# A change to a kernel

A Trainium2 kernel in raw Bass. Each change is traced through the code before it is run; then its result is given, and at the end why.

## The inputs

From the reference program:

~~~python
kernel_name = 'mk_seq_postln_d2_jaxref_r4_d88a14'
~~~

The reference program's inputs, by name, type and shape:

~~~text
L0_attn_x: float32 [4, 2048, 256]
L0_attn_Wq: float32 [256, 256]
L0_attn_bq: float32 [256]
L0_attn_Wk: float32 [256, 256]
L0_attn_bk: float32 [256]
L0_attn_Wv: float32 [256, 256]
L0_attn_bv: float32 [256]
L0_attn_Wo: float32 [256, 256]
L0_attn_bo: float32 [256]
L0_attn_orf: float32 [64, 16]
L0_ffn_w_gate: float32 [704, 256]
L0_ffn_w_up: float32 [704, 256]
L0_ffn_w_down: float32 [256, 704]
L1_attn_wq: float32 [256, 256]
L1_attn_wk_a: float32 [64, 256]
L1_attn_wk_b: float32 [256, 64]
L1_attn_wv_a: float32 [64, 256]
L1_attn_wv_b: float32 [256, 64]
L1_attn_wo: float32 [256, 256]
L1_ffn_w_router: float32 [256, 8]
L1_ffn_wi: float32 [8, 256, 1024]
L1_ffn_wo: float32 [8, 1024, 256]
~~~

## The kernel

This version passes the check below. Parts that the changes do not touch are left out, as marked.

~~~python
from collections import Counter
from contextlib import ExitStack
from itertools import chain
import numpy as np
import concourse.bass as bass
from concourse import mybir
F32 = mybir.dt.float32
BF16 = mybir.dt.bfloat16
I32 = mybir.dt.int32
U32 = mybir.dt.uint32
ALU = mybir.AluOpType
ACT = mybir.ActivationFunctionType
AX = mybir.AxisListType.X
P = 128
NT = 64
D = 256
# ... lines 17 to 20 left out
SLOTS = 1280
BIG = 16385.0
CAP = 160
# ... lines 24 to 65 left out
def prep_order(b):
    for c in range(4):
        for k in range(2):
            yield [("pt", b, c, k)]
        yield ([("pl", *divmod(4 * b + c + 1, 4))] if b and 4 * b + c + 1 < 16 else []) + [("pa", b, c)]
# ... lines 71 to 78 left out
def finish_order(b, quarters):
    for q4 in quarters:
# ... lines 81 to 84 left out
        for j in range(4):
            yield [("fo", T0 + j)]
# ... lines 87 to 92 left out
def route_order(g):
    if g == 0:
        yield [("r0", g)]
    for s in ("r1", "r2", "r3"):
# ... lines 97 to 99 left out
        yield [("r5", g, k)]
    for s in ("r6", "r7", "r8"):
        yield [(s, g)]
    for k in range(2):
        yield [("r9", g, k)]
    yield [("r10", g)]
def inverse_order(g):
    for j in range(9):
# ... lines 108 to 135 stand in the diff
    while streams:
        for s in list(streams):
            units = next(s, None)
            if units is None:
                streams.remove(s)
            else:
                plan += units
def woven(plan, *streams):
    at = [0.0] * len(streams)
    while True:
# ... lines 146 to 150 left out
        elif k == 0:
            return
def make_plan():
    plan, prepared, ready, rows, bg = [], set(), set(), set(), []
    moe = chain(route_order(0), inverse_order(0))
    groups = [divmod(n, 4) for n in range(16)]
# ... lines 157 to 166 left out
    def maxima():
        pend, carry, age = [], [], 0
        for n in range(16):
            for qc in range(4):
                for i in range(4):
                    for q in range(4):
                        for h in range(2):
                            age += 1
                            if age in (4, 8) and pend:
                                carry.append(pend.pop(0))
                            yield carry + [("M", n, qc, i, q, h), ("MR", n, qc, i, q, h)]
                            carry = []
                    if qc == 3 and n < 15:
                        while groups[n + 1][0] not in prepared:
                            background()
                        carry.append(("fm", n + 1, i))
# ... lines 183 to 328 left out
class Once:
    def __init__(self, eng):
        self.eng, self.seen = eng, {}
    def wait_ge(self, sem, value):
        if self.seen.get(sem.name, 0) < value:
            self.eng.wait_ge(sem, value)
            self.seen[sem.name] = value
A_STAGES = ("S", "R1", "pt", "pa", "px", "pp", "pv")
D_STAGES = ("M", "fo", "r6", "r8", "im")
def program(nc, t, ctx):
    plan = make_plan()
    at, a_no, d_no = {}, {}, {}
    before = {s: {} for s in ("num", "o", "wt")}
# ... lines 342 to 344 left out
        at[step] = times[step[0]]
# ... lines 346 to 351 left out
    def sem(name):
        return ctx.enter_context(nc.semaphore(name))
# ... lines 354 to 356 left out
    bank = lambda i, n=1: ps[:, 512 * i:512 * (i + n)]
# ... lines 358 to 366 left out
    top = [0]
    def take(name, shape, dt=F32):
        n = int(np.prod(shape[1:]))
        words = n if dt in (F32, I32, U32) else (n + 1) // 2
        with ExitStack() as place:
            if top[0]:
                place.enter_context(nc.sbuf_tensor(f"below_{name}", [P, top[0]], F32))
            v = place.enter_context(nc.sbuf_tensor(name, shape, dt))
        top[0] += (words + 7) // 8 * 8
        assert top[0] <= WORDS, (name, top[0])
        return v[tuple(slice(None) for _ in shape)]
    flat = lambda v: v.rearrange("p a b -> p (a b)")
# ... lines 379 to 382 left out
    top[0] = low_x
    W, wxn, wc = (take(n, [P, 1536]) for n in ("W", "wxn", "wc"))
    wsc, wrs = (take(n, [P, 96]) for n in ("wsc", "wrs"))
    top[0] = mark0
# ... lines 387 to 418 left out
    top[0] = mark0
# ... lines 420 to 449 left out
    mxr_at = top[0]
# ... lines 451 to 456 left out
    top[0] = 0
# ... lines 458 to 460 left out
    low_pb = top[0]
    Pb = [take(f"Pb{i}", [P, 512]) for i in range(8)] + [Pb9]
    aTb = [take(f"aTb{i}", [P, 2, 2048]) for i in range(2)]
    low3 = top[0]
# ... lines 465 to 467 left out
    mx4.append(take("mx41", [P, 16, 2]))
    assert top[0] <= top1, (top[0], top1)
# ... lines 470 to 472 left out
    top[0] = route_at
# ... lines 474 to 488 left out
    gt = [take(f"gt{g}", [P, 2, 10]) for g in range(2)]
    oh_at = top[0]
    tot = take("tot", [P, 512])
    inc = take("inc", [P, 512])
    mvt_at = top[0]
# ... lines 494 to 496 left out
    B_at = top[0]
    mk = take("mk", [P, 2, 32, 8])
    M = take("M", [P, 8, 2, 32], BF16)
    assert top[0] <= stack_at, (top[0], stack_at)
    top[0] = oh_at
    tri = take("tri", [P, 256])
    top[0] = oh_at
    oh = [take("oh0", [P, 8, P])]
    top[0] = hi3
    oh.append(take("oh1", [P, 8, P]))
    top[0] = mvt_at
    mvt = [take(f"mvt{i}", [P, 8, 5, 10]) for i in range(2)]
    top[0] = B_at
    Bk = take("Bk", [P, 64, 10])
# ... lines 511 to 537 stand in the diff
        top[0] = o
        wi.append(take(f"wi_e{e}", [P, 2, 1024]))
        wo.append(take(f"wo_e{e}", [P, 8, 256]))
    eo = [dram(f"eo{g}", (SLOTS + 1, D)) for g in range(2)]
    x1d = dram("x1d", (8192, D))
    x2d = dram("x2d", (8192, D))
    qd = dram("qd", (4, 6, 256, 2048), BF16)
    kd = dram("kd", (4, 6, 256, 2048), BF16)
    vdr = dram("vdr", (4, 16, 4, P, P))
    rd = dram("rd", (4, 512))
    (pe_k, pe_v, pe_kn, pe_phi, pe_kv, pe_kvt, pe_q, pe_nq, pe_pq, pe_den, pe_num, pe_o, pe_wt, pe_tt, pe_up,
     pe_dn, pe_fold, pe_A, pe_D, pe_V, pe_xt, pe_eu, pe_ed) = (sem(n) for n in (
        "pe_k", "pe_v", "pe_kn", "pe_phi", "pe_kv", "pe_kvt", "pe_q", "pe_nq", "pe_pq", "pe_den", "pe_num", "pe_o",
        "pe_wt", "pe_tt", "pe_up", "pe_dn", "pe_fold", "pe_A", "pe_D", "pe_V", "pe_xt", "pe_eu", "pe_ed"))
    (act_k, act_kn, act_phi, act_kvs, act_q, act_nq, act_pq, act_wq, act_wt, act_xa, act_ha, act_tt, act_up, act_norm, act_fold, act_A,
     act_Ob, act_r2, act_xt, act_eu, act_ed) = (sem(n) for n in (
        "act_k", "act_kn", "act_phi", "act_kvs", "act_q", "act_nq", "act_pq", "act_wq", "act_wt", "act_xa", "act_ha", "act_tt", "act_up", "act_norm",
        "act_fold", "act_A", "act_Ob", "act_r2", "act_xt", "act_eu", "act_ed"))
    (dve_setup, dve_v, dve_phi, dve_kvt, dve_nq, dve_rec, dve_at, dve_o, dve_bn, dve_ag, dve_norm,
     dve_wq, dve_qx, dve_qh, dve_rh, dve_up, dve_da, dve_D, dve_mx, dve_den, dve_vst, pool_ones, dve_tri,
     dve_route, dve_r1, dve_rM, dve_slots, dve_mix) = (sem(n) for n in (
        "dve_setup", "dve_v", "dve_phi", "dve_kvt", "dve_nq", "dve_rec", "dve_at", "dve_o",
        "dve_bn", "dve_ag", "dve_norm", "dve_wq", "dve_qx", "dve_qh", "dve_rh", "dve_up", "dve_da", "dve_D", "dve_mx",
        "dve_den", "dve_vst", "pool_ones", "dve_tri", "dve_route", "dve_r1", "dve_rM", "dve_slots", "dve_mix"))
    (pool_setup, pool_res, pool_k2, pool_phi, pool_q, pool_pq, pool_eps, pool_eps1, pool_rstd, pool_shift, pool_wq, pool_qx,
     pool_ps, pool_R2, pool_at) = (sem(n) for n in (
        "pool_setup", "pool_res", "pool_k2", "pool_phi", "pool_q", "pool_pq", "pool_eps",
        "pool_eps1", "pool_rstd", "pool_shift", "pool_wq", "pool_qx", "pool_ps", "pool_R2", "pool_at"))
    (ld_ident, ld_k, ld_v, ld_n, ld_orf, ld_q, ld_o, ld_selq, ld_w, ld_l1, ld_l2, ld_xc, ld_eb, ld_route, ld_rows, ld_at, ld_pk, ld_den) = (
        sem(n) for n in ("ld_ident", "ld_k", "ld_v", "ld_n", "ld_orf", "ld_q", "ld_o", "ld_selq", "ld_w", "ld_l1",
# ... lines 568 to 580 stand in the diff
    a_bank = lambda step: bank(6 if beside_ffn(step) else (a_no[step] - 1) % 3)
    beside_experts = lambda step: d_no[step] > d_no["phase3",]
    d_banks = lambda step: bank((6 + d_no[step] % 2) if beside_experts(step) else 4 + 2 * ((d_no[step] - 1) % 2), 2 if step[0] == "M" else 1)
    stats_at, norm_at, mix_at = {}, {}, {}
    for step in plan:
        if step[0] in ("st0", "st1", "st2", "yp"):
            stats_at[step] = len(stats_at) + 1
        if step[0] in ("ap0", "ap2", "yn"):
            norm_at[step] = len(norm_at) + 1
        if step[0] in ("yw", "yp"):
            mix_at[step] = len(mix_at) + 1
# ... lines 592 to 596 left out
    def tensor_program(eng):
        w = Once(eng)
        def mm(out, a, b, start=True, stop=True, skip=False):
            return eng.matmul(out, a, b, start=start, stop=stop, skip_group_check=skip)
        def tr(out, a, n=P):
            return eng.transpose(out, a, ident[0:n, 0:n])
        def k(C, ht):
            i = C % 2
            w.wait_ge(ld_k, 32)
            w.wait_ge(ld_xk[i], 16 * (C // 2 + 1))
            if ht:
                w.wait_ge(act_k, at["k", C, 0])
            elif C % 4:
                w.wait_ge(act_kn, at["kn", C - 1])
            elif C:
                w.wait_ge(dve_kvt, C // 4)
            mm(bank(0), WT["k"][:, 0, ht * P:(ht + 1) * P], xk[i][:, 0, :], True, False)
            mm(bank(0), WT["k"][:, 1, ht * P:(ht + 1) * P], xk[i][:, 1, :], False, True).then_inc(pe_k, 1)
        def v(C, g):
# ... lines 616 to 621 left out
            for j in (0, 1):
                for k in range(2):
                    d = mm(bank(0)[:, 256 * j:256 * j + 256], xk[i][:, k, (2 * g + j) * P:(2 * g + j + 1) * P], WT["v"][:, k, :], k == 0, k == 1)
# ... lines 625 to 655 left out
        def kvt(b):
# ... lines 657 to 660 left out
            tr(bank(0)[:, P:2 * P], kvS[:, P:2 * P]).then_inc(pe_kvt, 1)
# ... lines 662 to 674 left out
        def q(C, ht):
            i, b4 = C % 2, way_of(C)["banks"][0]
            w.wait_ge(ld_q, 32)
            w.wait_ge(ld_xq[i], 16 * (C // 2 + 1))
# ... lines 679 to 685 left out
            mm(bank(b4), WT["q"][:, 1, ht * P:(ht + 1) * P], xq_[i][:, 1, :], False, True).then_inc(pe_q, 1)
        def nq_(C):
# ... lines 688 to 692 left out
            mm(bank(b4)[0:96, :], nq[:, 1, :], way_of(C)["q2"][:, 1, :], False, True).then_inc(pe_nq, 1)
# ... lines 694 to 835 left out
        def pa(b, c):
# ... lines 837 to 840 left out
            mm(o, wkaT[:, 1, :], x2T[:, 1, :], False, True).then_inc(pe_A, 1)
# ... lines 842 to 859 left out
        def pv(b, c, j):
            w.wait_ge(act_A, a_of("pa", b, c))
            o = for_act("pv", b, c, j)
            mm(o[:, 0:256], lat[64:128, j * P:(j + 1) * P], wvb[64:128, :]).then_inc(pe_A, 1)
        def M_(n, qc, i, q, h):
# ... lines 865 to 870 left out
            d.then_inc(pe_D, 1)
        def R1(n, qc):
            w.wait_ge(dve_mx, at["mx", n, qc])
            o = for_act("R1", n, qc)
            tr(o[0:16, 0:P], mxr).then_inc(pe_A, 1)
        def S(n, st, i):
            s, (qc, kt) = 4 * (n % 2) + i, divmod(st, 16)
            w.wait_ge(ld_qk[n % 2], 144 * (n // 2 + 1))
# ... lines 879 to 881 left out
            mm(o, KS[0:98, s, kt * P:(kt + 1) * P], QS[0:98, s, qc * 512:(qc + 1) * 512]).then_inc(pe_A, 1)
        def V(n, st):
            x = at["V", n, st]
            qc, kt = divmod(st, 16)
            w.wait_ge(act_A, a_of("S", n, st, 3))
            if kt == 0 and at["c1", n, qc] > 1:
                w.wait_ge(act_Ob, at["c1", n, qc] - 1)
            for i in range(4):
                d = mm(bank(3)[32 * i:32 * i + 32, :], VA[n % 2][:, kt, 32 * i:32 * i + 32], Pb[(4 * x - 4 + i) % 9], kt == 0, kt == 15)
            d.then_inc(pe_V, 1)
        def fo(T):
# ... lines 893 to 895 left out
            o = for_dve("fo", T)
            for k in range(2):
                d = mm(o[:, 0:264], aTb[b % 2][:, k, T % 16 * P:(T % 16 + 1) * P], wo1[:, k, :], k == 0, k == 1)
            d.then_inc(pe_D, 1)
        def r6(g):
            w.wait_ge(dve_rM, 2 * g + 2)
            w.wait_ge(dve_tri, 1)
            o = for_dve("r6", g)
            mm(o, trib[:, P:2 * P], M.rearrange("p a b c -> p (a b c)")).then_inc(pe_D, 1)
        def r8(g):
            o = for_dve("r8", g)
            mm(o, trib[:, 0:P], M.rearrange("p a b c -> p (a b c)")).then_inc(pe_D, 1)
        def phase3():
            w.wait_ge(act_Ob, 64)
            w.wait_ge(act_A, a_no["phase3",])
            w.wait_ge(dve_D, d_no["phase3",])
        def im(g, j):
            w.wait_ge(dve_iv, at["iv", g, j])
            o = for_dve("im", g, j)
            for i in range(8):
                d = mm(o[:, 0:50], oh[j % 2][:, i, :], mvt[j % 2][:, i, :, :].rearrange("p a b -> p (a b)"), i == 0, i == 7)
            d.then_inc(pe_D, 1)
        def xt(g, b):
            w.wait_ge(ld_gx, 160 * (g + 1))
            if at["xt", g, b] > 1:
                w.wait_ge(act_xt, at["xt", g, b] - 1)
            for k in range(2):
                d = tr(bank(0)[:, P * k:P * k + P], xr[g][:, b, k * P:(k + 1) * P])
            d.then_inc(pe_xt, 1)
        def eu(g, e, n):
# ... lines 926 to 934 stand in the diff
                    d = mm(o[:, 160 * m:160 * m + 160], wi[e][:, k, f * P:(f + 1) * P], xT[:, k, c:c + 160], k == 0, k == 1)
            d.then_inc(pe_eu, 1)
        def ed(g, e):
# ... lines 938 to 951 stand in the diff
    def scalar_program(eng):
        w = Once(eng)
        def copy(out, a):
            return eng.activation(out, a, ACT.Copy, bias=0.0, scale=1.0)
        def k(C, ht):
            w.wait_ge(pe_k, at["k", C, ht])
            w.wait_ge(ld_k, 32)
            if C > 1:
                w.wait_ge(pe_phi, 4 * (C - 1))
            eng.activation(kT[C % 2][:, ht, :], bank(0), ACT.Identity, bias=bqk["k"][:, ht:ht + 1], scale=1.0).then_inc(act_k, 1)
        def kn(C):
# ... lines 963 to 965 left out
            copy(flat(ns[C % 2]), bank(0)[:, 0:64]).then_inc(act_kn, 1)
# ... lines 967 to 969 left out
        def kvs(b):
            w.wait_ge(pe_kv, 16 * (b + 1))
            w.wait_ge(pe_kvt, b)
            copy(kvS, bank(3)[:, 0:256]).then_inc(act_kvs, 1)
# ... lines 974 to 986 left out
        def wt(m, a):
            w.wait_ge(pe_wt, at["wt", m, a])
            n = 64 if a == 5 else P
            if m == 2:
                d = copy(wdT[0:n, a, :], bank(7)[0:n, 0:256])
            else:
                d = copy((wgT, wuT)[m][:, :, a * P:a * P + n], bank(7)[:, 0:256].rearrange("p (k n) -> p k n", k=2)[:, :, 0:n])
# ... lines 994 to 1001 left out
        def nq_(C):
# ... lines 1003 to 1008 left out
            copy(way_of(C)["stk"][0:96, :], bank(b4)[0:96, :]).then_inc(act_nq, 1)
        def pq(C, ht, g):
# ... lines 1011 to 1018 left out
            eng.activation(flat(way_of(C)["phq"][ht][:, 2 * g:2 * g + 2, :]), bank(b5, 2), ACT.Exp, bias=0.0, scale=1.0).then_inc(act_pq, 1)
        def phase1():
# ... lines 1021 to 1023 left out
            copy(flat(wqR), bank(6)).then_inc(act_fold, 1)
            w.wait_ge(pe_fold, 2)
            copy(wkR[0:64, :], bank(6)[0:64, 0:256]).then_inc(act_fold, 1)
            w.wait_ge(pe_fold, 4)
            copy(wo1[:, :, 256:264], bank(6)[:, 0:16].rearrange("p (a b) -> p a b", a=2)).then_inc(act_fold, 1)
# ... lines 1029 to 1065 left out
        def pt(b, c, k):
# ... lines 1067 to 1069 left out
            copy(x2T[:, k, :], o).then_inc(act_A, 1)
        def pa(b, c):
# ... lines 1072 to 1074 left out
            copy(lat, o).then_inc(act_A, 1)
        def px(b, c):
            o = from_pe("px", b, c)
            T0 = 16 * b + 4 * c
            copy(L[:, T0:T0 + 4, :].rearrange("p a b -> p (a b)"), o[:, 0:32]).then_inc(act_A, 1)
        def pp(b, c, qk, ht):
            w.wait_ge(pool_ps, 4 * (at["ps", b, c, qk] - 1))
            o = from_pe("pp", b, c, qk, ht)
            copy(pres[:, ht, :], o).then_inc(act_A, 1)
        def pv(b, c, j):
            w.wait_ge(dve_vst, 3)
            n, i = divmod(at["pv", b, c, j] - 1, 3)
            w.wait_ge(st_vst[i], 16 * n)
            o = from_pe("pv", b, c, j)
            copy(vst[i][:, :, 0:16], o[:, 0:256].rearrange("p (a b) -> p a b", a=16)).then_inc(act_A, 1)
        def R1(n, qc):
            w.wait_ge(ld_rows, 128 * (at["R1", n, qc] - 1))
            o = from_pe("R1", n, qc)
            copy(mres[0:16, :], o[0:16, 0:P]).then_inc(act_A, 1)
        def S(n, st, i):
            u = at["S", n, st, i]
            o = from_pe("S", n, st, i)
            if u > 9:
                w.wait_ge(pe_V, (u - 10) // 4 + 1)
            eng.activation(Pb[(u - 1) % 9], o, ACT.Exp, bias=0.0, scale=0.25).then_inc(act_A, 1)
        def c1(n, qc):
            w.wait_ge(pe_V, at["V", n, 16 * qc + 15])
            x = at["c1", n, qc]
            w.wait_ge(pool_at, x - 1)
            copy(Ob, bank(3)).then_inc(act_Ob, 1)
        def r2(g):
            w.wait_ge(dve_r1, g + 1)
            eng.activation(pr, tmp, ACT.Exp, bias=0.0, scale=1.0).then_inc(act_r2, 1)
        def xt(g, b):
            x = at["xt", g, b]
            w.wait_ge(pe_V, 1024)
            w.wait_ge(pe_xt, x)
            if b >= 5:
                w.wait_ge(pe_eu, at["eu", g, (P * (b - 4) - 1) // 160, 2])
            elif g:
                w.wait_ge(pe_eu, at["eu", 0, (P * (b + 6) - 1) // 160, 2])
            c = P * (b % 5)
            copy(xT[:, :, c:c + P], bank(0)[:, 0:256].rearrange("p (k t) -> p k t", k=2)).then_inc(act_xt, 1)
        def eu(g, e, n):
            i, fs, x = e % 2, ((0, 3), (3, 6), (6, 8))[n], at["eu", g, e, n]
# ... lines 1120 to 1136 stand in the diff
    def vector_program(eng):
        w = Once(eng)
        wide = lambda v, n, k: v.unsqueeze(2).to_broadcast([P, n, k])
        blk = lambda v: v.rearrange("p (b k) -> p b k", k=16)
        def quant(x, n, sc, rs, xn, own, made):
            eng.tensor_reduce(rs, blk(x), AX, ALU.max, apply_absolute_value=True).then_inc(own, 1)
            w.wait_ge(own, made + 1)
            eng.tensor_scalar(sc, rs, 1.0 / 6.0, 1e-12, ALU.mult, ALU.max).then_inc(own, 1)
# ... lines 1145 to 1147 left out
            eng.tensor_scalar(rs, rs, -(1.0 - 2.0 ** -24), None, ALU.mult).then_inc(own, 1)
            w.wait_ge(own, made + 4)
            eng.tensor_tensor(blk(xn), blk(x), wide(rs, n // 16, 16), ALU.mult).then_inc(own, 1)
# ... lines 1151 to 1160 left out
        def norm_apply(x, of, tiles=4):
            i = (stats_at[of] - 1) % 8
            w.wait_ge(pool_rstd, stats_at[of])
            for j in range(tiles):
                d = eng.tensor_scalar(x[:, j, :], x[:, j, :], mv[:, i, j, 0:1], rstd[:, i, j:j + 1], ALU.subtract, ALU.mult)
            d.then_inc(dve_norm, 1)
        def setup():
            eng.memset(Wblk, 0.0).then_inc(dve_setup, 1)
            w.wait_ge(ld_orf, 128)
            eng.tensor_scalar(Wblk, Wblk, 0.5, None, ALU.mult).then_inc(dve_setup, 1)
# ... lines 1171 to 1178 left out
        def v(C, g):
# ... lines 1180 to 1184 left out
            for j in (0, 1):
                d = eng.tensor_tensor(va[C % 2][:, 2 * g + j, :, 0:16], bank(0)[:, 256 * j:256 * j + 256].rearrange("p (a b) -> p a b", a=16),
                                      bvo["v"].rearrange("p (a b) -> p a b", a=16), ALU.add)
            d.then_inc(dve_v, 1)
        def phi_(n):
# ... lines 1190 to 1194 left out
            eng.tensor_tensor(phi[n % 3].rearrange("p (a b) -> p a b", a=16), bank(1, 2).rearrange("p (a b) -> p a b", a=16),
                              wide(ns[C % 2][:, j, :], 16, 64), ALU.add).then_inc(dve_phi, 1)
# ... lines 1197 to 1219 left out
        def num(C, ht):
# ... lines 1221 to 1229 left out
            eng.tensor_tensor(aT[C % 2][:, ht, :], bank(b4), f["rB"], ALU.mult).then_inc(dve_at, 1)
        def o(C, g):
# ... lines 1232 to 1235 left out
            eng.tensor_tensor(x, bank(bb).rearrange("p (a b) -> p a b", a=2), x, ALU.add).then_inc(dve_o, 1)
# ... lines 1237 to 1257 left out
        def up(T):
# ... lines 1259 to 1263 left out
            eng.tensor_tensor(hh[p % 2][:, 704 * b:704 * b + 704].rearrange("p (a b) -> p a b", a=2),
                              bank(2, 2).rearrange("p (a b) -> p a b", a=2)[:, :, 0:352],
                              sg[b].rearrange("p (a b) -> p a b", a=2), ALU.mult).then_inc(dve_up, 1)
# ... lines 1267 to 1273 left out
        def qb(p):
# ... lines 1275 to 1277 left out
            eng.scalar_tensor_tensor(out=hn[i], in0=hc, scalar=LEAST, in1=hn[i], op0=ALU.max, op1=ALU.add).then_inc(dve_qh, 1)
        def qc(p):
# ... lines 1280 to 1283 left out
            eng.tensor_tensor(blk(hn[i]), blk(hn[i]), wide(hs[i][0], 88, 16), ALU.mult).then_inc(dve_rh, 1)
        def da(T):
            w.wait_ge(pe_dn, T + 1)
            eng.tensor_tensor(X[:, T, :], bank(7)[:, 0:256], X[:, T, :], ALU.add).then_inc(dve_da, 1)
# ... lines 1288 to 1299 left out
        def mx(n, qc):
            w.wait_ge(dve_D, d_of("M", n, qc, 3, 3, 1))
            if at["mx", n, qc] > 1:
                w.wait_ge(pe_A, a_of("R1", *divmod(at["mx", n, qc] - 2, 4)))
            eng.tensor_reduce(mxr, mx4[qc % 2], AX, ALU.max, negate=True).then_inc(dve_mx, 1)
        def from_pe(*step):
            w.wait_ge(pe_D, d_no[step])
# ... lines 1307 to 1311 left out
        def fo(T):
# ... lines 1313 to 1316 left out
            eng.tensor_tensor(L[:, T, :], o[:, 256:264], L[:, T, :], ALU.add).then_inc(dve_D, 1)
        def st2(T0):
            w.wait_ge(dve_D, d_of("fo", T0 + 3))
# ... lines 1320 to 1367 left out
        def r6(g):
            w.wait_ge(dve_tri, 1)
            eng.tensor_copy(tot, from_pe("r6", g)).then_inc(dve_D, 1)
        def r7(g):
            w.wait_ge(dve_D, d_of("r6", g))
# ... lines 1373 to 1375 left out
        def r8(g):
            o = from_pe("r8", g)
            w.wait_ge(dve_route, made[0])
            eng.tensor_tensor(pos, o, inc, ALU.add).then_inc(dve_D, 1)
        def r9(g, k):
            if k == 0:
                w.wait_ge(dve_D, d_of("r8", g))
                chain(eng.tensor_scalar(inc, pos, float(CAP), 1e5, ALU.is_ge, ALU.mult))
                w.wait_ge(dve_route, made[0])
                chain(eng.tensor_tensor(pos, pos, inc, ALU.add))
            w.wait_ge(dve_route, made[0])
            chain(eng.tensor_tensor(tmp, pos.rearrange("p (a k c) -> p a k c", a=8, k=2)[:, :, k, :].rearrange("p e t -> p t e"), iot1, ALU.add))
            w.wait_ge(dve_route, made[0])
            chain(eng.tensor_tensor(tmp, tmp, mk[:, k, :, :], ALU.mult))
            w.wait_ge(dve_route, made[0])
            chain(eng.tensor_reduce(slotf[:, k, :], tmp, AX, ALU.add))
        def r10(g):
# ... lines 1393 to 1403 left out
            eng.scalar_tensor_tensor(out=K5[:, 1, :, 1], in0=val[:, 0, :], scalar=0.0, in1=tid[:, g, :], op0=ALU.is_equal, op1=ALU.mult)
            eng.scalar_tensor_tensor(out=K5[:, 0, :, 2], in0=slotf[:, 1, :], scalar=1.0, in1=val[:, 1, :], op0=ALU.add, op1=ALU.mult)
            eng.tensor_tensor(Bk, ge[:, :, 0:10], ge[:, :, 1:11], ALU.subtract)
            chain(eng.tensor_reduce(pm, ge[:, :, 1:11], AX, ALU.add))
            w.wait_ge(dve_route, made[0])
            chain(eng.scalar_tensor_tensor(out=pm, in0=pm, scalar=-128.0, in1=sf, op0=ALU.mult, op1=ALU.add))
        def iv(g, j):
            w.wait_ge(dve_route, made[0])
            if at["iv", g, j] > 2:
                w.wait_ge(pe_D, d_of("im", *divmod(at["iv", g, j] - 3, 8)))
            ks = slice(8 * j, 8 * j + 8)
            eng.tensor_tensor(oh[j % 2], wide(pm[:, ks], 8, P), iota.unsqueeze(1).to_broadcast([P, 8, P]), ALU.is_equal)
            eng.tensor_tensor(mvt[j % 2], Bk[:, ks, :].unsqueeze(2).to_broadcast([P, 8, 5, 10]),
                              K5.rearrange("p k t c -> p (k t) c")[:, ks, :].unsqueeze(3).to_broadcast([P, 8, 5, 10]), ALU.mult).then_inc(dve_iv, 1)
        def im(g, j):
            o = from_pe("im", g, j)[:, 0:50].rearrange("p (a b) -> p a b", a=5)
            if j:
                w.wait_ge(dve_D, d_of("im", g, j - 1))
                eng.tensor_tensor(acc, o, acc, ALU.add).then_inc(dve_D, 1)
            else:
                eng.tensor_copy(acc, o).then_inc(dve_D, 1)
        def it(g):
            w.wait_ge(dve_D, d_of("im", g, 7))
            eng.tensor_copy(gt[g], acc[:, 3:5, :])
            eng.tensor_scalar(tf[:, 0, :], acc[:, 0, :], -1.0, 0.0, ALU.add, ALU.max)
            chain(eng.tensor_scalar(tz, acc[:, 1:3, :], 0.0, BIG, ALU.is_equal, ALU.mult))
            w.wait_ge(dve_route, made[0])
            chain(eng.scalar_tensor_tensor(out=tf[:, 1:3, :], in0=acc[:, 1:3, :], scalar=-1.0, in1=tz, op0=ALU.add, op1=ALU.add))
            w.wait_ge(dve_route, made[0])
# ... lines 1433 to 1450 stand in the diff
                                             op0=ALU.mult, op1=ALU.add)
            d.then_inc(dve_mix, 1)
            w.wait_ge(dve_mix, mix_at["yp", g, f])
            norm_stats(z, ("yp", g, f), 5)
        def yn(g, f):
            norm_apply(xr[g][:, 5 * f:5 * f + 5, :], ("yp", g, f), 5)
        stages = {"setup": setup, "w0": w0, "wq": wq, "v": v, "phi": phi_, "kvt": kvt, "nq": nq_, "num": num, "o": o, "st0": st0,
                  "ap0": ap0, "phase1": phase1, "qx": qx, "up": up, "qa": qa, "qb": qb, "qc": qc, "da": da, "st1": st1,
                  "phase2b": phase2b, "MR": MR, "mx": mx, "ob": ob, "fo": fo, "st2": st2, "ap2": ap2, "r0": r0, "r1": r1,
                  "r3": r3, "r4": r4, "r5": r5, "r6": r6, "r7": r7, "r8": r8, "r9": r9, "r10": r10, "iv": iv, "im": im, "it": it, "yw": yw, "yp": yp,
                  "yn": yn}
# ... lines 1462 to 1464 left out
    def pool_program(eng):
        w = Once(eng)
        def setup():
# ... lines 1468 to 1471 left out
            eng.tensor_copy(flat(selq[0:96]), flat(phq[0][0:96, 0:2, :])).then_inc(pool_setup, 1)
        def res(C):
# ... lines 1474 to 1476 left out
            eng.tensor_tensor(x, x, bvo["o"].unsqueeze(1).to_broadcast([P, 4, D]), ALU.add).then_inc(pool_res, 1)
        def k(C, ht):
# ... lines 1479 to 1481 left out
            eng.tensor_tensor(k2[C % 2][:, ht, :], x, x, ALU.mult).then_inc(pool_k2, 1)
        def phi_(n):
            w.wait_ge(act_phi, n + 1)
            eng.tensor_scalar(phi[n % 3], phi[n % 3], 1e-6, 0.125, ALU.add, ALU.mult).then_inc(pool_phi, 1)
        def rounded(x, c, sc, own, made):
            eng.tensor_scalar(c, c, LEAST, None, ALU.max).then_inc(own, 1)
            w.wait_ge(own, made + 1)
            eng.tensor_tensor(x, x, c, ALU.add).then_inc(own, 1)
# ... lines 1490 to 1493 left out
            eng.tensor_tensor(x, x, sc.unsqueeze(2).to_broadcast(list(x.shape)), ALU.mult).then_inc(own, 1)
# ... lines 1495 to 1497 left out
        def q(C, ht):
# ... lines 1499 to 1504 left out
            eng.tensor_tensor(way_of(C)["q2"][:, ht, :], x, x, ALU.mult).then_inc(pool_q, 1)
        def pq(C, ht, g):
            x = way_of(C)["phq"][ht][:, 2 * g:2 * g + 2, :]
            w.wait_ge(act_pq, at["pq", C, ht, g])
            eng.tensor_scalar(x, x, 1e-6, 0.125, ALU.add, ALU.mult).then_inc(pool_pq, 1)
        def stats(*step):
# ... lines 1511 to 1515 left out
            eng.tensor_scalar(vpe[:, i, 0:k], mv[:, i, 0:k, 1], EPS_LN, None, ALU.add).then_inc(pool_eps, 1)
            w.wait_ge(pool_eps, n)
            eng.tensor_tensor(rstd[:, i, 0:k], vpe[:, i, 0:k], nhalf[:, 0:k], ALU.pow).then_inc(pool_rstd, 1)
        def oe(n, qc):
            w.wait_ge(act_Ob, at["c1", n, qc])
            w.wait_ge(ld_den, 16 * at["oe", n, qc])
            eng.tensor_tensor(den, Ob, den, ALU.mult).then_inc(pool_at, 1)
        def st0(C):
            stats("st0", C)
        def st1(T0):
            i = (stats_at["st1", T0] - 1) % 8
            stats("st1", T0)
            eng.tensor_scalar(shift[:, i, :], mv[:, i, 0:4, 0], -1.0, None, ALU.mult).then_inc(pool_eps1, 1)
            w.wait_ge(pool_eps1, T0 // 4 + 1)
            w.wait_ge(pool_rstd, stats_at["st1", T0])
            eng.tensor_tensor(shift[:, i, :], shift[:, i, :], rstd[:, i, 0:4], ALU.mult).then_inc(pool_shift, 1)
        def st2(T0):
            stats("st2", T0)
        def yp(g, f):
            stats("yp", g, f)
        def of(T0):
# ... lines 1537 to 1539 left out
            eng.tensor_tensor(c, mv[:, i, 0:4, 1], rstd[:, i, 0:4], ALU.mult).then_inc(pool_of, 1)
            w.wait_ge(pool_of, x + 1)
            eng.tensor_tensor(c, c, rstd[:, i, 0:4], ALU.mult).then_inc(pool_of, 1)
            w.wait_ge(pool_of, x + 2)
            eng.tensor_scalar(c, c, EPS_LN, None, ALU.add).then_inc(pool_of, 1)
            w.wait_ge(pool_of, x + 3)
            eng.tensor_tensor(c, c, nhalf[:, 0:4], ALU.pow).then_inc(pool_of, 1)
            w.wait_ge(pool_of, x + 4)
            w.wait_ge(st_x2, 16 * (T0 // 4 + 1))
            for j in range(4):
                d = eng.tensor_scalar(eb[:, j, :], eb[:, j, :], c[:, j:j + 1], None, ALU.mult)
            d.then_inc(pool_of, 1)
# ... lines 1552 to 1580 left out
            eng.tensor_copy(mrow[0:16, 1, :], mres[0:16, :]).then_inc(pool_R2, 1)
        def gx(g, b):
            w.wait_ge(dve_slots, g + 1)
            w.wait_ge(st_x2, 16 * 8 * (g + 1))
            w.wait_ge(pe_D, d_of("M", 15, 3, 3, 3, 1))
            if g:
                w.wait_ge(ld_at, 64 * 64)
            eng.indirect_dma_start(
                out=xr[g][:, b, :], out_offset=None, in_=x2d[0:4096 * (g + 1), :],
# ... lines 1590 to 1597 stand in the diff
                w.wait_ge(pe_ed, 16)
# ... lines 1599 to 1605 stand in the diff
                    out=y[:, j, :], out_offset=None, in_=eo[g][:, :],
                    in_offset=bass.IndirectOffsetOnAxis(ap=tabs[g][:, 2, 5 * f + j:5 * f + j + 1], axis=0),
                    bounds_check=SLOTS, oob_is_err=False).then_inc(ld_gp[f], 16)
        def ys(g, f):
            w.wait_ge(dve_norm, norm_at["yn", g, f])
            w.wait_ge(st_of, 16 * 8 * (g + 1))
            for b in range(5 * f, 5 * f + 5):
                eng.indirect_dma_start(
                    out=t["out"][:, :], out_offset=bass.IndirectOffsetOnAxis(ap=tabs[g][:, 1, b:b + 1], axis=0),
                    in_=xr[g][:, b, :], in_offset=None, bounds_check=8191, oob_is_err=False).then_inc(st_fin, 16)
        stages = {"setup": setup, "res": res, "k": k, "phi": phi_, "wa": wa, "q": q, "pq": pq, "st0": st0, "st1": st1, "st2": st2,
                  "yp": yp, "of": of, "phase1": phase1, "xa": xa, "phase2": phase2, "ps": ps, "oe": oe, "R2": R2, "gx": gx,
                  "gp": gp, "ys": ys}
# ... lines 1619 to 1621 left out
    def sync_program(eng):
        w = Once(eng)
        load = eng.dma_start
        rows = lambda d, T0: d[P * T0:P * T0 + 512, :].rearrange("(a p) d -> p a d", p=P)
        def fetch(C, buf, s):
            load(flat(buf), t["xT"][C, :, :]).then_inc(s, 16)
        def setup():
            load(ident, t["ident"]).then_inc(ld_ident, 16)
            load(flat(WT["k"]), t["WkT"]).then_inc(ld_k, 16)
            fetch(0, xk[0], ld_xk[0])
            fetch(1, xk[1], ld_xk[1])
            load(bqk["k"], t["bk"]).then_inc(ld_k, 16)
            load(flat(WT["v"]), t["WvT"]).then_inc(ld_v, 16)
            load(bvo["v"], t["bv"]).then_inc(ld_v, 16)
            load(n8, t["n8"]).then_inc(ld_n, 16)
            load(flat(nq), t["nq"]).then_inc(ld_n, 16)
# ... lines 1638 to 1640 left out
            load(flat(WT["q"]), t["WqT"]).then_inc(ld_q, 16)
            load(flat(WT["o"]), t["WoT"]).then_inc(ld_o, 16)
            load(bqk["q"], t["bq"]).then_inc(ld_q, 16)
            load(bvo["o"], t["bo"]).then_inc(ld_o, 16)
            load(flat(phq[0][0:96, 0:2, :]), t["selq"]).then_inc(ld_selq, 16)
            fetch(0, xq_[0], ld_xq[0])
            fetch(1, xq_[1], ld_xq[1])
# ... lines 1648 to 1651 left out
        def w0():
            w.wait_ge(dve_setup, 5)
            for g in range(2):
                load(eo[g][SLOTS:SLOTS + 1, :], W[0:1, 0:256]).then_inc(st_clear, 16)
# ... lines 1656 to 1673 left out
        def phase1():
# ... lines 1675 to 1677 left out
            load(flat(wq1), t["wq1"]).then_inc(ld_l1, 16)
            load(eb[:, 3, 0:128], t["wkb"]).then_inc(ld_l1, 16)
            load(flat(wo1d), t["wo1"]).then_inc(ld_l1, 16)
            load(flat(wkaT), t["wkvaT"]).then_inc(ld_l2, 16)
            load(wvb[64:128, :], t["wvbT"]).then_inc(ld_l2, 16)
            load(wo1[:, :, 0:256], t["wo1T"].rearrange("p (a b) -> p a b", a=2)).then_inc(ld_l2, 16)
            load(flat(wr8), t["wr"]).then_inc(ld_l2, 16)
# ... lines 1685 to 1704 left out
        def fm(n, i):
# ... lines 1706 to 1708 left out
            if n:
                w.wait_ge(pe_D, d_of("M", n - 1, 3, i, 3, 1))
# ... lines 1711 to 1720 left out
        def fetch_group(n, i):
            b, g = divmod(n, 4)
            prepared(w, b)
            if n > 1:
                w.wait_ge(pe_A, a_of("S", n - 2, 63, 3))
                w.wait_ge(pe_V, 64 * (n - 1))
            h, s = 4 * g + i, 4 * (n % 2) + i
            load(QS[0:96, s, :], qd[b, :, 16 * h:16 * h + 16, :]).then_inc(ld_qk[n % 2], 16)
            load(KS[0:96, s, :], kd[b, :, 16 * h:16 * h + 16, :]).then_inc(ld_qk[n % 2], 16)
            if i == 0:
                load(VA[n % 2], vdr[b, :, g].rearrange("k p c -> p k c")).then_inc(ld_qk[n % 2], 16)
# ... lines 1732 to 1746 left out
        def og(n, qc):
            b, g = divmod(n, 4)
            x, r = at["og", n, qc], 64 * (g % 2)
            w.wait_ge(pool_at, x)
            if b > 1:
                w.wait_ge(pe_D, d_of("fo", 16 * (b - 2) + 15))
            for i in range(4):
                load(aTb[b % 2][r + 16 * i:r + 16 * i + 16, g // 2, 512 * qc:512 * qc + 512], den[32 * i:32 * i + 16, :]).then_inc(ld_at, 16)
        def fl(T0):
            if T0:
                w.wait_ge(st_of, 16 * (T0 // 4))
# ... lines 1758 to 1772 left out
        def of(T0):
            w.wait_ge(pool_of, 5 * at["of", T0])
            load(rows(t["out"], T0), eb).then_inc(st_of, 16)
        def we(e):
            if e < 2:
                w.wait_ge(pe_A, a_of("S", 14, 63, 3))
            elif e == 2:
                w.wait_ge(pe_D, d_of("fo", 47))
            elif e == 3:
                w.wait_ge(pe_D, d_of("M", 15, 3, 3, 3, 1))
            elif e == 7:
                w.wait_ge(pe_D, d_of("fo", 63))
            else:
                w.wait_ge(pe_A, a_no["phase3",])
# ... lines 1787 to 1810 stand in the diff
        w.wait_ge(st_of, 16 * 16)
        w.wait_ge(st_fin, 16 * 20)
    block = ctx.enter_context(nc.Block())
    block.tensor(tensor_program)
    block.scalar(scalar_program)
    block.vector(vector_program)
    block.gpsimd(pool_program)
    block.sync(sync_program)
# ... lines 1819 to 1893 left out
~~~

## The check

Each version is built for the chip and then run in the instruction-level simulator with its race detector on. The run must end, and the outputs must be finite and agree with the reference within bounds. A version can fail by a data race, a semaphore race, a deadlock, NaN or inf, wrong values, a read of memory that it has not written, or a refusal by the build. The simulator fills memory that was never written with NaN and refuses most reads of bytes that still belong to an earlier tile. The race detector takes semaphore waits and drains, with what follows from them, as order. Queue order serves between TensorE's matmuls and transposes, except in the row-tile case below; on another engine it does not order a compute instruction's write after an earlier compute instruction's read, whatever the distance. It also counts as data races, when nothing orders them, two engines on one PSUM bank and 32-partition quadrant, reads included; two matmuls from different row tiles of one tiling mode into one bank and quadrant; and two Pool instructions in which different Q7 cores both read or both write the same 16 partitions, the cores being counted from each operand's start partition. A wait on an engine's compute instruction covers its earlier compute instructions. Most reads of SBUF or PSUM bytes last written under another tensor's name are refused, padding included.

## Change 1, to the kernel above

~~~diff
--- before.py
+++ after.py
@@ -108,28 +108,34 @@
         yield ([("iv", g, j)] if j < 8 else []) + ([("im", g, j - 1)] if j else [])
     yield [("it", g)]
 def experts_order(g):
-    yield [("xt", g, 0)]
-    yield [("xt", g, 1)]
+    came = lambda e: range((160 * e + 127) // 128, (160 * (e + 1) + 127) // 128)
+    done = lambda e: range(160 * e // 128, 160 * (e + 1) // 128)
+    def back(e):
+        yield from ([("yt", g, b), ("yw", g, b)] for b in done(e))
+    yield from ([("xt", g, b)] for b in came(0))
     for e in range(8):
-        for n in range(3):
-            yield [("eu", g, e, n)]
+        yield [("eu", g, e, 0)]
+        if e > 1:
+            yield from back(e - 2)
+        yield [("eu", g, e, 1)]
+        yield [("eu", g, e, 2)]
         if e < 7:
-            for b in range((160 * (e + 1) + 127) // 128, (160 * (e + 2) + 127) // 128):
-                yield [("xt", g, b)]
+            yield from ([("xt", g, b)] for b in came(e + 1))
         if e:
             yield [("ed", g, e - 1)]
+    yield from back(6)
     yield [("ed", g, 7)]
+    yield from back(7)
 def final_order(g):
-    yield [("yo", g, 0), ("yo", g, 1)] if g else [("yo", g, 0)]
-    yield [("yw", g, 0), ("gp", g, 0)]
     if g == 0:
-        yield [("yp", g, 0)]
-        yield [("yo", g, 1), ("yn", g, 0), ("ys", g, 0)]
-        yield [("yw", g, 1), ("gp", g, 1)]
-        yield [("yp", g, 1)]
-        yield [("yn", g, 1), ("ys", g, 1)]
+        for f in range(2):
+            yield []
+            yield [("gp", g, f)]
+            yield []
+            yield [("yp", g, f)]
+            yield [("yn", g, f), ("ys", g, f)]
     else:
-        yield [("yw", g, 1), ("gp", g, 1), ("yp", g, 0), ("yn", g, 0)]
+        yield [("gp", g, 0), ("gp", g, 1), ("yp", g, 0), ("yn", g, 0)]
         yield [("ys", g, 0), ("yp", g, 1), ("yn", g, 1), ("ys", g, 1)]
 def together(plan, *streams):
     streams = list(streams)
@@ -511,27 +517,25 @@
     top[0] = low3
     ge = take("ge", [P, 64, 11])
     K5 = take("K5", [P, 2, 32, 5])
-    xr, yown, ypar = [], [], []
+    xr, ypar = [], []
     top[0] = low_pb
     xT = take("xT", [P, 2, 640])
     h3 = [take(f"h3{i}", [P, 8, 160]) for i in range(2)]
     assert top[0] <= low_pb + 4096
     top[0] = stack_at + 4096
     xr.append(take("xr0", [P, 10, 256]))
-    er = [take(f"er{i}", [P, 2, 256]) for i in range(2)]
-    assert top[0] <= mxr_at
+    er = take("er", [P, 6, 256])
+    assert top[0] <= mxr_at, (top[0], mxr_at)
     top[0] = low3
     xr.append(take("xr1", [P, 10, 256]))
     assert top[0] <= hi3 + 1024
     top[0] = hi3 + 1024
-    yown.append(take("yown0", [P, 5, 256]))
+    ypar.append(take("ypar0", [P, 5, 256]))
     assert top[0] <= route_at
     top[0] = mxr_at
-    ypar.append(take("ypar0", [P, 5, 256]))
+    yT = take("yT", [P, 2, 640])
     top[0] = 0
     ypar.append(take("ypar1", [P, 10, 256]))
-    top[0] = 8192
-    yown.append(take("yown1", [P, 10, 256]))
     half = lambda buf, g, f: buf[g][:, 5 * f:5 * f + 5, :] if g else buf[0]
     wi, wo = [], []
     for e, o in enumerate((0, 8192, 24576, stack_at, 4096, 12288, 16384, 28672)):
@@ -568,13 +572,15 @@
                          "ld_l2", "ld_xc", "ld_eb", "ld_route", "ld_rows", "ld_at", "ld_pk", "ld_den"))
     st_clear, st_x1, st_x2, st_parts, st_rd = (sem(n) for n in ("st_clear", "st_x1", "st_x2", "st_parts", "st_rd"))
     ld_x = [sem(f"ld_x{i}") for i in range(8)]
-    ld_xk, ld_xq, ld_qk, st_er, ld_own, ld_gp = (
+    ld_xk, ld_xq, ld_qk, ld_gp = (
         [sem(f"{n}{i}") for i in range(2)]
-        for n in ("ld_xk", "ld_xq", "ld_qk", "st_er", "ld_own", "ld_gp"))
+        for n in ("ld_xk", "ld_xq", "ld_qk", "ld_gp"))
     st_vst = [sem(f"st_vst{i}") for i in range(3)]
     ld_qm = [sem(f"ld_qm{i}") for i in range(4)]
     ld_we = [sem(f"ld_we{i}") for i in range(8)]
-    ld_gx, st_of, st_fin, pool_of, dve_iv = (sem(n) for n in ("ld_gx", "st_of", "st_fin", "pool_of", "dve_iv"))
+    ld_gx, st_of, st_fin, pool_of, dve_iv, pe_yt, act_yt = (
+        sem(n) for n in ("ld_gx", "st_of", "st_fin", "pool_of", "dve_iv", "pe_yt", "act_yt"))
+    st_er = [sem(f"st_er{i}") for i in range(6)]
     a_of = lambda *step: a_no[step]
     d_of = lambda *step: d_no[step]
     beside_ffn = lambda step: step[0] in ("pt", "pa", "px", "pp", "pv") and step[1] == 0
@@ -926,9 +932,9 @@
             i, fs, x = e % 2, ((0, 1, 2), (3, 4, 5), (6, 7))[n], at["eu", g, e, n]
             w.wait_ge(act_xt, at["xt", g, (160 * e + 159) // P])
             w.wait_ge(ld_we[e], 32)
-            if x > 4:
-                w.wait_ge(act_eu, x - 4)
-            o = bank((1, 2, 3, 5)[(x - 1) % 4])
+            if x > 3:
+                w.wait_ge(act_eu, x - 3)
+            o = bank(1 + (x - 1) % 3)
             c = 160 * e % 640
             for m, f in enumerate(fs):
                 for k in range(2):
@@ -938,14 +944,22 @@
             w.wait_ge(act_eu, at["eu", g, e, 2])
             if at["ed", g, e] > 1:
                 w.wait_ge(act_ed, at["ed", g, e] - 1)
-            for s in range(2):
+            for k in range(2):
                 for f in range(8):
-                    d = mm(bank(4)[0:80, 256 * s:256 * s + 256], h3[e % 2][:, f, 80 * s:80 * s + 80], wo[e][:, f, :], f == 0, f == 7)
+                    d = mm(bank(4)[:, 160 * k:160 * k + 160], wo[e][:, f, k * P:(k + 1) * P], h3[e % 2][:, f, :], f == 0, f == 7)
             d.then_inc(pe_ed, 1)
+        def yt(g, b):
+            x = 10 * g + b
+            w.wait_ge(act_ed, 8 * g + (P * b + P - 1) // 160 + 1)
+            w.wait_ge(act_yt, x)
+            c = P * (b % 5)
+            for k in range(2):
+                d = tr(bank(5)[:, P * k:P * k + P], yT[:, k, c:c + P])
+            d.then_inc(pe_yt, 1)
         stages = {"k": k, "v": v, "kn": kn, "phi": phi_, "kv": kv, "kvt": kvt, "wt": wt, "q": q, "nq": nq_, "pq": pq, "num": num,
                   "o": o, "phase1": phase1, "tt": tt, "up": up, "dn": dn, "phase2": phase2, "pt": pt, "pa": pa, "px": px,
                   "pp": pp, "pv": pv, "M": M_, "R1": R1, "S": S, "V": V, "fo": fo,
-                  "r6": r6, "r8": r8, "im": im, "phase3": phase3, "xt": xt, "eu": eu, "ed": ed}
+                  "r6": r6, "r8": r8, "im": im, "phase3": phase3, "xt": xt, "eu": eu, "ed": ed, "yt": yt}
         for step in plan:
             if step[0] in stages:
                 stages[step[0]](*step[1:])
@@ -1120,17 +1134,26 @@
             w.wait_ge(pe_eu, x)
             if 8 * g + e > 1:
                 w.wait_ge(pe_ed, 8 * g + e - 1)
-            eng.activation(flat(h3[i][:, fs[0]:fs[1], :]), bank((1, 2, 3, 5)[(x - 1) % 4])[:, 0:160 * (fs[1] - fs[0])], ACT.Relu,
+            eng.activation(flat(h3[i][:, fs[0]:fs[1], :]), bank(1 + (x - 1) % 3)[:, 0:160 * (fs[1] - fs[0])], ACT.Relu,
                            bias=0.0, scale=1.0).then_inc(act_eu, 1)
         def ed(g, e):
-            i, x = e % 2, 8 * g + e
+            x = 8 * g + e
             w.wait_ge(pe_ed, x + 1)
-            w.wait_ge(st_er[i], 16 * (x // 2))
-            copy(flat(er[i][0:80]), bank(4)[0:80, :]).then_inc(act_ed, 1)
+            if x > 3:
+                w.wait_ge(pe_yt, 10 * ((x - 4) // 8) + (160 * ((x - 4) % 8 + 1) - 1) // P + 1)
+            c = 160 * (e % 4)
+            copy(yT[:, :, c:c + 160], bank(4)[:, 0:320].rearrange("p (k t) -> p k t", k=2)).then_inc(act_ed, 1)
+        def yt(g, b):
+            x = 10 * g + b
+            w.wait_ge(pe_yt, x + 1)
+            if x > 5:
+                w.wait_ge(st_er[x % 6], 16 * (x // 6))
+                w.wait_ge(dve_mix, mix_at["yw", *divmod(x - 6, 10)])
+            copy(er[:, x % 6, :], bank(5)[:, 0:256]).then_inc(act_yt, 1)
         stages = {"k": k, "kn": kn, "phi": phi_, "kvs": kvs, "wa": wa, "xa": xa, "ha": ha, "wt": wt, "q": q, "nq": nq_, "pq": pq,
                   "phase1": phase1, "tt": tt,
                   "up": up, "ap1": ap1, "phase2b": phase2b, "pt": pt, "pa": pa, "px": px, "pp": pp, "pv": pv, "R1": R1, "S": S,
-                  "c1": c1, "r2": r2, "xt": xt, "eu": eu, "ed": ed}
+                  "c1": c1, "r2": r2, "xt": xt, "eu": eu, "ed": ed, "yt": yt}
         for step in plan:
             if step[0] in stages:
                 stages[step[0]](*step[1:])
@@ -1433,18 +1456,16 @@
             chain(eng.tensor_scalar(tf[:, 2, :], tf[:, 2, :], float(SLOTS), None, ALU.min))
             w.wait_ge(dve_route, made[0])
             eng.tensor_copy(tabs[g], tf).then_inc(dve_slots, 1)
-        def yw(g, f):
-            z, y = xr[g][:, 5 * f:5 * f + 5, :], half(yown, g, f)
-            w.wait_ge(pe_xt, 10 * (g + 1))
+        def yw(g, b):
+            z = xr[g][:, b, :]
+            w.wait_ge(pe_xt, at["xt", g, b])
             w.wait_ge(ld_gx, 160 * (g + 1))
-            w.wait_ge(ld_own[f], 16 * (g + 1))
-            for j in range(5):
-                d = eng.scalar_tensor_tensor(out=z[:, j, :], in0=y[:, j, :], scalar=gt[g][:, 0, 5 * f + j:5 * f + j + 1], in1=z[:, j, :],
-                                             op0=ALU.mult, op1=ALU.add)
-            d.then_inc(dve_mix, 1)
+            w.wait_ge(act_yt, 10 * g + b + 1)
+            eng.scalar_tensor_tensor(out=z, in0=er[:, (10 * g + b) % 6, :], scalar=gt[g][:, 0, b:b + 1], in1=z,
+                                     op0=ALU.mult, op1=ALU.add).then_inc(dve_mix, 1)
         def yp(g, f):
             z, y = xr[g][:, 5 * f:5 * f + 5, :], half(ypar, g, f)
-            w.wait_ge(dve_mix, mix_at["yw", g, f])
+            w.wait_ge(dve_mix, mix_at["yw", g, 5 * f + 4])
             w.wait_ge(ld_gp[f], 80 * (g + 1))
             for j in range(5):
                 d = eng.scalar_tensor_tensor(out=z[:, j, :], in0=y[:, j, :], scalar=gt[g][:, 1, 5 * f + j:5 * f + j + 1], in1=z[:, j, :],
@@ -1590,8 +1611,8 @@
                 in_offset=bass.IndirectOffsetOnAxis(ap=tabs[g][:, 0, b:b + 1], axis=0),
                 bounds_check=4096 * (g + 1) - 1, oob_is_err=False).then_inc(ld_gx, 16)
         def gp(g, f):
-            for k in range(2):
-                w.wait_ge(st_er[k], 64 * (g + 1))
+            for i in range(6):
+                w.wait_ge(st_er[i], 16 * ((10 * g + 15 - i) // 6))
             w.wait_ge(st_clear, 32)
             w.wait_ge(dve_slots, g + 1)
             if g:
@@ -1599,7 +1620,8 @@
             elif f:
                 w.wait_ge(dve_mix, mix_at["yp", g, 0])
             else:
-                w.wait_ge(pe_V, 1024)
+                w.wait_ge(st_of, 256)
+                w.wait_ge(pe_D, d_of("fo", 63))
             y = half(ypar, g, f)
             for j in range(5):
                 eng.indirect_dma_start(
@@ -1787,24 +1809,13 @@
                 w.wait_ge(pe_V, 1024)
             load(flat(wi[e]), t["wi"][e, :, :]).then_inc(ld_we[e], 16)
             load(flat(wo[e]), t["wo2"][e, :, :]).then_inc(ld_we[e], 16)
-        def ed(g, e):
-            i = e % 2
-            w.wait_ge(act_ed, at["ed", g, e])
-            load(eo[g][CAP * e:CAP * e + CAP, :].rearrange("(a p) d -> p a d", p=80), er[i][0:80]).then_inc(st_er[i], 16)
-        def yo(g, f):
-            for k in range(2):
-                w.wait_ge(st_er[k], 16 * (4 * g + 2 * f + 2))
-            if g:
-                w.wait_ge(pe_ed, 8 + 2)
-            elif f:
-                w.wait_ge(dve_mix, mix_at["yw", g, 0])
-            else:
-                w.wait_ge(st_of, 256)
-                w.wait_ge(pe_D, d_of("fo", 63))
-            load(half(yown, g, f), eo[g][640 * f:640 * f + 640, :].rearrange("(a p) d -> p a d", p=P)).then_inc(ld_own[f], 16)
+        def yt(g, b):
+            x = 10 * g + b
+            w.wait_ge(act_yt, x + 1)
+            load(eo[g][P * b:P * b + P, :], er[:, x % 6, :]).then_inc(st_er[x % 6], 16)
         stages = {"setup": setup, "res": res, "w0": w0, "wl": wl, "v": v, "fq": fq, "phase1": phase1, "ap1": ap1, "phase2": phase2,
                   "pl": pl, "ps": ps, "pv": pv, "fm": fm, "R2": R2, "fetch": fetch_group, "oa": oa, "oc": oc, "od": od, "og": og, "fl": fl, "ap2": ap2, "r0": r0, "of": of,
-                  "we": we, "ed": ed, "yo": yo}
+                  "we": we, "yt": yt}
         for step in plan:
             if step[0] in stages:
                 stages[step[0]](*step[1:])
~~~

### Trace

1. Hunks in order.
 - Orders: `experts_order` gains `came`, `done`, `back` and the steps `yt` and `yw` per 128-row block. `final_order` loses `yo` and its own `yw`.
 - Space: `er` becomes one `[P, 6, 256]` tile, `yT` takes `mxr_at`, `ypar0` moves to `hi3 + 1024`, and `yown` goes.
 - Semaphores: `st_er` goes from 2 to 6, `pe_yt` and `act_yt` are new, `ld_own` goes.
 - TensorE: `eu` uses banks 1 to 3, `ed` puts D on partitions in bank 4, `yt` transposes into bank 5.
 - ScalarE: `ed` copies to `yT`, `yt` copies to `er`.
 - VectorE: `yw` works per block from `er`.
 - Pool `gp` has new waits. Sync stores by `yt`.

2. Orders by hand. `done(0)` = range(0,1), `done(1)` = {1}, `done(2)` = {2}, `done(3)` = {3,4}, `done(4)` = {5}, `done(5)` = {6}, `done(6)` = {7}, `done(7)` = {8,9}. All ten blocks appear once, in order. `came(0)` = {0,1}, as before. `back(e-2)` comes in trip e after `eu(e,0)`, and `ed(e-2)` came at the end of trip e-1. So each `yt` follows the `ed` it needs.

3. Expert product. `mm(bank(4)[:, 160*k:...], wo[e][:, f, k*P:(k+1)*P], h3[e % 2][:, f, :], ...)`: stationary 128x128, moving 128x160, output 128x160 fp32. Both halves take 320 of the bank's 512 words. The two groups share the bank, but the k=0 group is closed before k=1 starts. The Trainium skill's PSUM page says a first matmul clears bits over the zero region and leaves data, so half 0 survives. The result is transposed as `yT` wants.

4. Does `eu` reuse a bank too soon? With x=4 it goes to bank 1 and waits `act_eu` 1, the reader of x=1. x=48 waits 45, the same bank (47%3 = 44%3 = 2). ScalarE reads with the same index. The first three uses follow `phase3`, which waits for `act_Ob` 64, the A steps and the D steps. Closed.

5. Bank 5. `yt` writes it after `w.wait_ge(act_yt, x)`, so the previous copy has finished; ScalarE reads after `pe_yt` x+1. The late D steps use `6 + d_no[step] % 2`, so banks 6 and 7, and `xt` uses bank 0. Earlier D users of bank 5 are drained by `phase3`. No pair of engines meets there.

6. `yT` as a ring of 640 columns. `yt` b=0 waits `act_ed` 127//160+1 = 1; b=1 waits 2; b=4 waits 639//160+1 = 4; b=9 waits 8. With g=1, b=0 waits 9. Columns `P*(b%5)` match `160*(e%4)`, since both wrap at 640. Overwrite: x=4 waits `pe_yt` 159//128+1 = 2, and blocks 0 and 1 are the readers of columns 0 to 159. x=7 waits 5. x=8 waits 799//128+1 = 7, blocks 5 and 6 of group 0. x=15 waits 10+4+1 = 15. All correct.

7. Can that wait block for ever? `ed(0,4)` comes at the end of trip 5; blocks 0 to 4 were issued by then, and it needs 2. `ed(0,7)` needs 5 and seven or eight have been issued. ScalarE's `yt` x waits `yw` of x-6, which stands earlier in the plan. TensorE, ScalarE, VectorE and sync follow the same plan order, and each printed wait of the new steps names an earlier step.

8. `er` slots. x=6 goes to slot 0 and waits `st_er[0]` 16 and `yw(0,0)`; x=19 goes to slot 1 and waits 48 (x = 1, 7, 13) and `yw(1,3)`. The DMA reader and the VectorE reader are both covered. May `st_er` be met by another store's increments? Store x=10 on slot 4 is issued after `act_yt` 11, and that copy waited for `st_er[4]` 16, so the stores of a slot are serial. The counts are unambiguous.

9. `gp` waits. `(10*g+15-i)//6` gives 2,2,2,2,1,1 for g=0 and 4,4,3,3,3,3 for g=1, sums 10 and 20. Every store has landed before the gathers. The zero row still has `st_clear` 32.

10. `gp(0,0)` now waits `st_of` 256 on Pool, where the Pool `of` steps also run. Is this a self-deadlock if an `of` stands later? Before the change, sync's `yo(0,0)`, the first unit of the same stream, waited the same 256, and sync itself issues the `of` stores in plan order. The plan therefore had all of them before that unit, and `gp(0,0)` is in the second unit. The assembly of the streams is left out, but nothing printed moves their start earlier.

11. New places. `ypar0` stands where `yown0` stood, with the waits of `yo` (`st_of` 256, `fo` 63) carried over; f=1 reuses it after `yp(0,0)`. `ypar1` at 0 overlaps expert 0's weights, and the printed `pe_ed` 16 covers that. `yT` has 1280 words, exactly the old `ypar0` at `mxr_at`.

12. `yT` is written earlier than `ypar0` was. The old guard for those bytes was `pe_V` 1024. ScalarE's `ed` follows its own `xt`, which waits `pe_V` 1024, and `pe_ed` covers TensorE's `phase3`. The tiles at `mxr_at` are left out; on the printed lines this is the same release, met earlier.

13. Space of `er`: 6*256 = 1536 words against 1024 before. `xr0` has 2560, so the end is `stack_at + 8192`. The assert compares it with `mxr_at`, whose value is left out. Growth is 2 KiB per partition. The added bytes belonged to earlier tenants of the stack; the first `er` write follows `pe_yt` 1 and so all matmuls up to `phase3`.

14. `yw`. It rewrites block b of `xr` after `pe_xt` of that block and `ld_gx` 160*(g+1); other blocks are not touched. `er` is read after `act_yt` 10g+b+1. `gt[g]` was written before a waited `dve_route` step in `it`. `yp` waits `mix_at["yw", g, 5f+4]`, and since blocks are in order that covers the five it uses. Operands are SBUF on VectorE with a [P,1] scalar, all legal.

15. Removed names. `yown`, `ld_own` and `yo` vanish together with their waits. `ld_gp[f]` of g=1 comes after Pool's `ys(0,1)`, which waits for `yn(0,1)`, so the 80 and 160 counts do not mix. Empty units in `together` merely add nothing; only `None` ends a stream.

16. The arithmetic, the rings and the counts all close. The riskiest new access is ScalarE's write of `yT` at `mxr_at`, closed by `w.wait_ge(pe_ed, x + 1)` behind `phase3` and `pe_V` 1024. The remaining doubts are the unseen size before `mxr_at` and the unseen stream assembly. The forecast is a pass.

Verdict before the run: it passes the check (chance of passing: 81 in 100).

### Result

The version passed the check. It also gave the right result on a Trainium2 chip.

## Why change 1 passed

A near version failed with a semaphore race:

~~~text
SemaphoreRace: Activation (I-36758) waits for semaphore $225 st_er1 >= 16, which can be met by SP (I-49200) (incremented it to 16) and also by SP (I-49210) (incremented it to 48): on hardware the wait may pass after either.
~~~

From that version to this one:

~~~diff
--- before.py
+++ after.py
@@ -573,7 +573,7 @@
     st_clear, st_x1, st_x2, st_parts, st_rd = (sem(n) for n in ("st_clear", "st_x1", "st_x2", "st_parts", "st_rd"))
     ld_x = [sem(f"ld_x{i}") for i in range(8)]
-    ld_xk, ld_xq, ld_qk, st_er, ld_gp = (
+    ld_xk, ld_xq, ld_qk, ld_gp = (
         [sem(f"{n}{i}") for i in range(2)]
-        for n in ("ld_xk", "ld_xq", "ld_qk", "st_er", "ld_gp"))
+        for n in ("ld_xk", "ld_xq", "ld_qk", "ld_gp"))
     st_vst = [sem(f"st_vst{i}") for i in range(3)]
     ld_qm = [sem(f"ld_qm{i}") for i in range(4)]
@@ -581,4 +581,5 @@
     ld_gx, st_of, st_fin, pool_of, dve_iv, pe_yt, act_yt = (
         sem(n) for n in ("ld_gx", "st_of", "st_fin", "pool_of", "dve_iv", "pe_yt", "act_yt"))
+    st_er = [sem(f"st_er{i}") for i in range(6)]
     a_of = lambda *step: a_no[step]
     d_of = lambda *step: d_no[step]
@@ -1147,5 +1148,5 @@
             w.wait_ge(pe_yt, x + 1)
             if x > 5:
-                w.wait_ge(st_er[x % 2], 16 * ((x - 6) // 2 + 1))
+                w.wait_ge(st_er[x % 6], 16 * (x // 6))
                 w.wait_ge(dve_mix, mix_at["yw", *divmod(x - 6, 10)])
             copy(er[:, x % 6, :], bank(5)[:, 0:256]).then_inc(act_yt, 1)
@@ -1611,6 +1612,6 @@
                 bounds_check=4096 * (g + 1) - 1, oob_is_err=False).then_inc(ld_gx, 16)
         def gp(g, f):
-            for k in range(2):
-                w.wait_ge(st_er[k], 80 * (g + 1))
+            for i in range(6):
+                w.wait_ge(st_er[i], 16 * ((10 * g + 15 - i) // 6))
             w.wait_ge(st_clear, 32)
             w.wait_ge(dve_slots, g + 1)
@@ -1812,5 +1813,5 @@
             x = 10 * g + b
             w.wait_ge(act_yt, x + 1)
-            load(eo[g][P * b:P * b + P, :], er[:, x % 6, :]).then_inc(st_er[x % 2], 16)
+            load(eo[g][P * b:P * b + P, :], er[:, x % 6, :]).then_inc(st_er[x % 6], 16)
         stages = {"setup": setup, "res": res, "w0": w0, "wl": wl, "v": v, "fq": fq, "phase1": phase1, "ap1": ap1, "phase2": phase2,
                   "pl": pl, "ps": ps, "pv": pv, "fm": fm, "R2": R2, "fetch": fetch_group, "oa": oa, "oc": oc, "od": od, "og": og, "fl": fl, "ap2": ap2, "r0": r0, "of": of,
~~~

The place most easily broken is the reuse of the six `er` slots by DMA stores. The passing version gives each slot its own semaphore: `load(eo[g][P * b:P * b + P, :], er[:, x % 6, :]).then_inc(st_er[x % 6], 16)`, and the copy waits `w.wait_ge(st_er[x % 6], 16 * (x // 6))`. Store x+6 of a slot is issued after `act_yt` x+7, and that copy has waited for store x. So only one store per semaphore is in flight, and each count has one meaning.

The near version had six slots on two semaphores. Copy x=7 waited `st_er[1]` for 16*((7-6)//2+1) = 16. Stores x=1, 3 and 5 all increment that semaphore (16, 32, 48), and their slots first fill without a store wait, so all three may be in flight. That fits the message's SP increments to 16 and to 48; the waiting I-36758 is likely `yt(0, 7)`, the stores likely x=1 and x=5.

The rule comes from the message and from the Trainium skill's DMA page: DMAs sharing a semaphore can fill a count together, so it asks for one semaphore per in-flight slot. The final waits in `gp` were recounted per slot: sums 10 and 20.

The trace in hindsight. Step 8 decided it: it asked whether another store's increment could meet the wait, and closed it with the serial stores of one slot (x=10 on slot 4 after `st_er[4]` 16). Its numbers and those of steps 6 and 9 recount. Steps 10, 12, 13 and 15 rested in part on left-out lines: the stream assembly, the tiles at `mxr_at` and earlier users of the stack. The build and run settle the space assert and the deadlock doubt for the simulator; the chip run gave the right result.

To carry over. When a DMA buffer ring is deepened, check that each slot has its own completion semaphore, or that every increment a wait does not count is ordered after that wait or after the increments it counts, and recount every wait on it, the final drain included.
